# A change to a kernel

A Trainium2 kernel in raw Bass. Each change is traced through the code before it is run; then its result is given, and at the end why.

## The inputs

From the reference program:

~~~python
kernel_name = 'mk_adaln_d2_jaxref_r8_e407d8'
~~~

The reference program's inputs, by name, type and shape:

~~~text
L0_attn_x: float32 [2, 1024, 256]
L0_attn_W_key: float32 [64, 256]
L0_attn_W_value: float32 [64, 256]
L0_attn_W_output: float32 [256, 64]
L0_attn_W_shift: float32 [256, 256]
L0_attn_gate: float32 [256]
L0_attn_time_decay: float32 [64]
L0_attn_time_first: float32 [64]
L0_attn_ln_gamma: float32 [256]
L0_attn_ln_beta: float32 [256]
L0_ffn_router_w: float32 [256, 16]
L0_ffn_gate_w: float32 [16, 256, 96]
L0_ffn_up_w: float32 [16, 256, 96]
L0_ffn_down_w: float32 [16, 96, 256]
L0_c: float32 [2, 256]
L0_wmod: float32 [256, 1536]
L1_attn_attn_norm_w: float32 [256]
L1_attn_q_w: float32 [256, 256]
L1_attn_k_w: float32 [256, 256]
L1_attn_v_w: float32 [256, 512]
L1_attn_g_w: float32 [256, 512]
L1_attn_o_w: float32 [512, 256]
L1_attn_gnorm_w: float32 [64]
L1_attn_mlp_norm_w: float32 [256]
L1_attn_gate_w: float32 [256, 1408]
L1_attn_down_w: float32 [704, 256]
L1_ffn_wq_gate: int32 [704, 256]
L1_ffn_s_gate: float32 [704]
L1_ffn_wq_up: int32 [704, 256]
L1_ffn_s_up: float32 [704]
L1_ffn_wq_down: int32 [256, 704]
L1_ffn_s_down: float32 [256]
L1_c: float32 [2, 256]
L1_wmod: float32 [256, 1536]
~~~

## The kernel

This version passes the check below. Parts that the changes do not touch are left out, as marked.

~~~python
from contextlib import ExitStack
import numpy as np
import concourse.bass as bass
from concourse import mybir
F32 = mybir.dt.float32
F32R = mybir.dt.float32r
I32 = mybir.dt.int32
U32 = mybir.dt.uint32
ALU = mybir.AluOpType
ACT = mybir.ActivationFunctionType
AX = mybir.AxisListType
P = 128
B, T, D = 2, 1024, 256
J = T // P
KC = D // P
S = 64
E, FE = 16, 96
# ... lines 18 to 20 left out
NT = 2 * B * T // P + E - 1
ROWS = NT * P
H, DK, DV = 8, 32, 64
HV = H * DV
INTER = 704
IG = 2
IW = INTER // IG
HC = (INTER + P - 1) // P
RC = P // IG
MODS = 6
# ... lines 31 to 34 left out
class Signal:
    def __init__(self, sem, per_turn, ahead=False):
        self.sem, self.per_turn, self.ahead = sem, per_turn, ahead
        self.base = per_turn if ahead else 0
    def now(self, turn, k=0):
        return turn * self.per_turn + (self.base + k + 1)
    def before(self, turn, k=0):
# ... lines 42 to 58 left out
def f32(ap):
    return ap.bitcast(F32)
def product3(nc, out, terms, first=True, last=True):
# ... lines 62 to 67 left out
class Memory(dict):
    def __init__(self, nc, stack, phase="", where=None):
        self.nc, self.stack, self.phase = nc, stack, phase
        self.where = {} if where is None else where
    def tile(self, name, shape, dt):
        self.where[self.phase + name] = (self.nc.sbuf_base + 31) // 32 * 32
        return self.stack.enter_context(self.nc.sbuf_tensor(self.phase + name, [P] + list(shape), dt))
    def over(self, host, name, shape, skip=0, dt=F32):
        self[name] = self.nc.alloc_sbuf_tensor_at(self.phase + name, [P] + list(shape), dt, offset=self.where[host] + skip)
        return self[name]
    def add(self, name, shape, dt=F32):
        self[name] = self.tile(name, shape, dt)
        return self[name]
    def pair(self, name, shape):
        self[name] = [self.tile(f"{name}_{x}", shape, F32R) for x in ("hi", "lo")]
        return self[name]
    def slots(self, names, shape, n, dt=F32):
        for name in names:
            self[name] = [self.tile(f"{name}{s}", shape, dt) for s in range(n)]
    def pair_slots(self, names, shape, n):
        for name in names:
            self[name] = [[self.tile(f"{name}{s}_{x}", shape, F32R) for x in ("hi", "lo")] for s in range(n)]
def flat(ap):
    return ap.rearrange("p a b -> p (a b)")
# ... lines 92 to 104 left out
def build(nc, a, out):
    with ExitStack() as ctx:
        bank = [ctx.enter_context(nc.psum_tensor(f"bank{i}", [P, 512], F32)) for i in range(8)]
        live = []
        def sem(name):
            live.append(nc.alloc_semaphore(name=name))
            return live[-1]
# ... lines 112 to 115 left out
        where = {}
        keep = Memory(nc, ctx, where=where)
# ... lines 118 to 139 left out
        with ExitStack() as early:
            lay0 = Memory(nc, early, where=where)
            lay0.add("w0", [W0N])
            lay0.add("decay", [1])
            lay0.add("ln_col", [2, KC])
            lay0.add("neg_u", [S])
            lay0.add("w_exp", [E, EW])
# ... lines 147 to 155 stand in the diff
        keep.pair("w_mlp", [KC, 2 * INTER])
        keep.pair("w_mlp_down", [HC, D])
        keep.add("r2", [B, J, D])
        with ExitStack() as tmp:
            retention(nc, sem, a, bank, keep, Memory(nc, tmp, "ret_", where), slot_out)
        keep.pair("w_ffn", [KC, 2 * INTER])
        keep.pair("w_ffn_down", [HC, D])
        with ExitStack() as tmp:
            gated_mlp(nc, sem, a, bank, keep, Memory(nc, tmp, "mlp_", where), ("mlp", "ffn"), out)
# ... lines 165 to 173 left out
def opening(nc, sem, a, bank, keep, lay0, m, slot_in, slot_out):
    H2, GT = J // 2, 2 * B
    GROUPS = ((0, 2), (2, 2), (4, 2), (6, 1), (7, 1))
    G = len(GROUPS)
    LAST = [t + n - 1 for t, n in GROUPS]
    CHOOSE, PLACE = 5, 6
    END = J + 5
    w0 = lay0["w0"]
# ... lines 182 to 188 stand in the diff
    m["rows"] = [m["all_rows"], m["all_rows"]]
    m.add("sign", [D])
    m.add("pick", [B, P])
# ... lines 192 to 209 left out
    for name, n in (("x", 2 * B), ("mix", B), ("res", B)):
        m.slots([name + "_stats"], [n, 6], 2)
        m.slots([name + "_mv"], [n, 2], 2)
# ... lines 213 to 233 stand in the diff
    m.add("pages", [E], I32)
    for name in ("grown", "reach", "ahead", "further", "worth"):
        m.add(name, [E])
    m.add("numbers", [2])
    m.add("zeros", [D])
    def signal(name, per_turn=1):
        return Signal(sem("front_" + name), per_turn)
    x_var, x_rstd, x_shift, xn, xT, feat = (signal(n) for n in ("x_var", "x_rstd", "x_shift", "xn", "xT", "feat"))
    xT.per_turn = B
    mixed, mix_var, mix_rstd, mix_shift, mn, mT, mfeat = (signal(n) for n in (
        "mixed", "mix_var", "mix_rstd", "mix_shift", "mn", "mT", "mfeat"))
# ... lines 245 to 252 stand in the diff
    numbers, numbers_turned, tabled = (sem(f"front_{n}") for n in ("numbers", "numbers_turned", "table"))
    v_steps, p_steps = sem("front_v_steps"), sem("front_p_steps")
    c_in, ident_in, small, weights_in, c_tanh, gate_tanh, exps, silu, picked, w0_ready, out_scaled = (sem(n) for n in (
        "c_loaded", "ident_loaded", "small_loaded", "weights_loaded", "c_tanh_done", "gate_tanh_done", "exps_done", "silu_ready",
        "pick_ready", "w0_ready", "out_weights_scaled"))
    wmod_in = [sem(f"wmod_loaded{n}") for n in range(3)]
    x_loaded = [sem(f"x_loaded{t}") for t in range(H2)]
    rows_done, rows_copied, rows_ready, cols_done, cols_copied, wide_done, wide_copied = (sem(n) for n in (
        "rows_product", "rows_copied", "rows_ready", "columns_product", "columns_copied", "rows_repeated", "rows_kept"))
    x_in = [sem(f"slots_loaded{s}") for s in range(AHEAD)]
# ... lines 263 to 268 stand in the diff
    def AT(b): return bank[5 if b == 0 else 1][:, 0:D]
    def wide(g): return GROUPS[g][1] * B
    def tokens(g): return slice(GROUPS[g][0], GROUPS[g][0] + GROUPS[g][1])
# ... lines 272 to 279 stand in the diff
    def x_tile(t, b, h): return keep["x"][:, b, t + h * H2, :]
# ... lines 281 to 291 stand in the diff
    def Y(i): return bank[6 + i % 2]
    down_parts = [(e, f0, n) for e in range(E) for f0, n in ((0, min(FE, P - e * FE % P)), (P - e * FE % P, e * FE % P + FE - P)) if n > 0]
    n_loaded = 2 * KC * (J // 2) + len(down_parts)
    with nc.Block() as block:
        @block.sync
        def _(sp):
            sp.dma_start(m["c_col"][:], a["c"]).then_inc(c_in, 16)
            sp.dma_start(m["wmod"][0][:, :, 0:2 * D], a["wmod"][0][:, :, 0:2 * D]).then_inc(wmod_in[0], 16)
# ... lines 300 to 303 left out
            sp.dma_start(m["wmod"][0][:, :, 2 * D:MODS * D], a["wmod"][0][:, :, 2 * D:MODS * D]).then_inc(wmod_in[1], 16)
            sp.dma_start(m["iota"][:], a["iota"].partition_broadcast(P)).then_inc(iota_in, 16)
            w, q_n = lay0["w_exp"], E // (J // 2)
            for q in range(J // 2):
                for h, name in enumerate(("w_gate", "w_up")):
                    for c in range(KC):
                        first = (2 * c + h) * FE
# ... lines 311 to 316 left out
            sp.dma_start(m["wmod"][1][:], a["wmod"][1]).then_inc(wmod_in[2], 16)
            sp.wait_ge(rows_done, 2)
            sp.wait_ge(cols_done, 1)
            for name in ("w_qkvg", "w_o"):
                full = lay0[name + "_raw"]
                for k in range(full.shape[1]):
                    sp.dma_start(full[:, k].rearrange("p (j n) -> p j n", j=J), a[name][:, :, k].rearrange("j p n -> p j n")).then_inc(raw_in, 16)
            sp.wait_ge(ready, 3)
            sp.dma_start(slot_in.rearrange("(i p) d -> p i d", p=P), m["zeros"][:].unsqueeze(1).to_broadcast([P, NT, D])).then_inc(zeroed, 16)
# ... lines 326 to 331 left out
        def _(pool):
# ... lines 333 to 339 left out
            def scatter(t):
                pool.wait_ge(slots_out.sem, slots_out.now(group(t)))
# ... lines 342 to 351 left out
            nc.gpsimd.memset(m["ones"][:], 1.0).then_inc(ready, 1)
            nc.gpsimd.memset(m["zeros"][:], 0.0)
            for name in ("limit", "offset"):
                nc.gpsimd.memset(m[name][0][:], 0.0)
            nc.gpsimd.memset(m["numbers"][:], 0.0)
            nc.gpsimd.memset(m["base"][0][:], 0.0).then_inc(ready, 1)
            nc.gpsimd.iota(m["row_number"][:], [[0, 1]], base=0, channel_multiplier=P).then_inc(ready, 1)
            pool.wait_ge(ready, 3)
            nc.gpsimd.affine_select(out=m["before"][:], in_=m["ones"][:], pattern=[[1, P]], compare_op=ALU.is_ge, fill=0.0,
                                    base=-1, channel_multiplier=-1).then_inc(ready, 1)
            for t in range(H2):
                rsqrt(t, "x", x_var, x_rstd)
            for k in range(END + 1):
# ... lines 365 to 370 left out
            for t in range(END - 7, J):
                scatter(t)
# ... lines 373 to 395 stand in the diff
        @block.vector
        def _(v):
# ... lines 398 to 425 left out
            def silu_of_c():
# ... lines 427 to 431 left out
                    last = nc.vector.tensor_copy(m["pick"][0:B, b, :], keep["ident"][0:B, b:b + 1].to_broadcast([B, P]))
                last.then_inc(picked, 1)
            def columns(l):
                v.wait_ge(cols_done, l + 1)
                kept, n = cols_kept(l), 2 * B
                nc.vector.tensor_copy(kept[:, 0:n], cols_bank(l)[:, 0:n])
                nc.vector.tensor_scalar(kept[:, n:2 * n], cols_bank(l)[:, n:2 * n], 1.0, None, ALU.add).then_inc(cols_copied, 1)
# ... lines 439 to 444 left out
                nc.vector.tensor_scalar(keep["norm16"][:], keep["norm_cols"][:], float(D) ** 0.5, None, ALU.mult)
                nc.vector.tensor_scalar(keep["gnorm4"][:], keep["gnorm_col"][:], float(DV) ** 0.5, None, ALU.mult)
# ... lines 447 to 453 left out
            def finish_rows(l):
                v.wait_ge(rows_copied, 2 * l + 2)
                rows, sign = m["rows"][l][0:B], m["sign"][0:B]
                last = nc.vector.tensor_scalar(rows[:, SCALED[l], :], rows[:, SCALED[l], :], 1.0, None, ALU.add)
                for n in GATES[l]:
                    gate = rows[:, n, :]
                    step(nc.vector.tensor_scalar(sign, gate, 0.0, 2.0, ALU.is_ge, ALU.mult))
                    step(nc.vector.tensor_scalar(sign, sign, 1.0, None, ALU.subtract))
                    step(nc.vector.tensor_tensor(gate, gate, sign, ALU.mult))
                    step(nc.vector.scalar_tensor_tensor(gate, gate, MIN_GATE, sign, ALU.max, ALU.mult))
                v.sem_inc(rows_ready, 1)
            def output_weights():
                v.wait_ge(wide_copied, B)
# ... lines 467 to 488 left out
            def add_attention(j):
# ... lines 490 to 494 left out
                v.sem_inc(attn_used.sem, 1)
                moments(j % 2, "res", [keep["x"][:, b, j, :] for b in range(B)], res_var)
            def modulated(j):
# ... lines 498 to 500 left out
                v.wait_ge(wide_copied, 2 * B)
# ... lines 502 to 508 left out
                    last = nc.vector.scalar_tensor_tensor(m["h"][:, j, b, :], centred[:, b, :], rstd[:, b:b + 1], keep["mlp_shift_scale"][:, b, 0, :],
                                                          ALU.mult, ALU.add)
# ... lines 511 to 521 stand in the diff
                nc.vector.tensor_tensor(m["lead"][s][:, 0:n], best[:, :, 0:1].rearrange("p n a -> p (n a)"),
                                        best[:, :, 1:2].rearrange("p n a -> p (n a)"), ALU.subtract).then_inc(lead.sem, 1)
# ... lines 524 to 540 stand in the diff
                v.wait_ge(counts.sem, counts.now(g))
                step(nc.vector.tensor_scalar(m["pages"][:], CNT, float(P - 1), None, ALU.add))
                step(nc.vector.tensor_scalar(m["pages"][:], m["pages"][:], -P, None, ALU.bitwise_and))
                step(nc.vector.tensor_copy(limit[1 - s][:], m["pages"][:]))
                nc.vector.tensor_tensor(m["reach"][:], limit[1 - s][:], offset[s][:], ALU.add)
# ... lines 546 to 550 left out
                step(nc.vector.tensor_tensor(offset[1 - s][:], offset[s][:], m["further"][:], ALU.add))
            def place(g):
                s, n = g % 2, wide(g)
                where, later = m["position"][s][:, 0:n], m["later"][s][:, 0:n]
# ... lines 555 to 571 stand in the diff
                    nc.vector.tensor_scalar(keep["weight"][:, k, tokens(g), :].rearrange("p t b -> p (t b)"), m["lead_th"][s][:, 0:n],
# ... lines 573 to 579 stand in the diff
                step(nc.vector.tensor_copy(m["row"][:], m["row_number"][:]))
            def make_table():
                step(nc.vector.tensor_scalar(flat(m["passed"][:]), flat(m["ends"][:]), m["row"][:], None, ALU.is_le))
                step(nc.vector.tensor_tensor(m["passed"][:], m["passed"][:], over_tiles(m["worth"][:], G), ALU.mult))
                nc.vector.tensor_reduce(m["numbers"][:, 0:1], flat(m["passed"][:]), AX.X, ALU.add).then_inc(numbers, 1)
                v.wait_ge(numbers_turned, 1)
                nc.vector.tensor_copy(lay0["table"][0:2, :], TAB).then_inc(tabled, 1)
# ... lines 587 to 597 left out
            finish_rows(0)
            constants()
# ... lines 600 to 605 stand in the diff
                    moments_of_mixed(k - 1)
                if k == 2:
# ... lines 608 to 611 left out
                    key_argument(k - 2)
                if 0 <= k - 1 < J:
# ... lines 614 to 638 stand in the diff
                for n in range(2):
                    act.wait_ge(rows_done, 2 * l + n + 1)
                    nc.scalar.copy(flat(m["rows"][l][0:B, 2 * n:2 * n + 2, :]), rows_bank(l, n)[0:B, :]).then_inc(rows_copied, 1)
            def keep_wide(numbers):
                for n in numbers:
                    act.wait_ge(wide_done, n + 1)
                    nc.scalar.copy(wide_to[n], wide_bank(n)[:]).then_inc(wide_copied, 1)
# ... lines 646 to 653 left out
            def mixed_normalized(j):
                s = j % 2
                act.wait_ge(mix_shift.sem, mix_shift.now(j))
                for b in range(B):
                    last = nc.scalar.activation(m["mn"][s][:, b, :], MIXED[:, b * D:(b + 1) * D], ACT.Identity, bias=m["mix_shift"][s][:, b:b + 1],
                                                scale=m["mix_rstd"][s][:, b:b + 1])
                last.then_inc(mn.sem, 1)
            def mixed_features(j):
# ... lines 662 to 665 left out
                last.then_inc(mfeat.sem, 1)
# ... lines 667 to 673 left out
            def turned_h(j):
                act.wait_ge(hT.sem, hT.now(j))
                nc.scalar.copy(flat(m["hT"][j % 2][:]), HT[:]).then_inc(h_copied.sem, 1)
            def lead_of(g):
                act.wait_ge(lead.sem, lead.now(g))
                n = wide(g)
                nc.scalar.activation(m["lead_th"][g % 2][:, 0:n], m["lead"][g % 2][:, 0:n], ACT.Tanh, scale=0.5).then_inc(lead_tanh.sem, 1)
# ... lines 681 to 687 left out
            nc.scalar.activation(m["c_th"][:], m["c_col"][:], ACT.Tanh, scale=0.5).then_inc(c_tanh, 1)
            act.dma_start(w0[:, KV:OUT0], a["w_kv"]).then_inc(weights_in, 16)
            act.dma_start(w0[:, ROUT:W0N], a["router"]).then_inc(weights_in, 16)
            act.dma_start(lay0["ln_col"][:], a["ln_cols"]).then_inc(small, 16)
# ... lines 692 to 696 left out
            nc.scalar.activation(m["gate_th"][:], m["gate_bc"][:], ACT.Tanh, scale=0.5).then_inc(gate_tanh, 1)
            nc.scalar.activation(m["u_exp"][:], m["u_bc"][:], ACT.Exp).then_inc(exps, 1)
            nc.scalar.activation(lay0["decay"][:], m["dec_raw"][:], ACT.Exp).then_inc(exps, 1)
            for k in range(END + 1):
# ... lines 701 to 714 left out
                    key_exp(k - 2)
                if 0 <= k - 1 < J:
# ... lines 717 to 726 stand in the diff
            def expert_silu(i):
                act.wait_ge(e_gu.sem, e_gu.now(i))
                if i >= 2:
                    act.wait_ge(e_hid.sem, e_hid.now(i - 2))
                nc.scalar.activation(m["e_silu"][i % 2][:], GU(i)[:, 0:FE], ACT.Silu).then_inc(e_silu.sem, 1)
            def expert_result(i):
                act.wait_ge(e_down.sem, e_down.now(i))
# ... lines 734 to 739 stand in the diff
                if 0 <= k - 4 < NT:
# ... lines 741 to 746 stand in the diff
                for i in range(4):
                    n = (0, 6)[l] + i
                    for k in range(KC):
                        last = nc.tensor.matmul(cols_bank(l)[:, i * B:(i + 1) * B], m["wmod"][l][:, k, n * P:(n + 1) * P], m["c_silu"][:, l, k, :],
                                                start=(k == 0), stop=(k == KC - 1))
                last.then_inc(cols_done, 1)
            def mod_rows(l):
                parts = (((0, 2 * D, 4 * D),), ((0, 4 * D, 6 * D),)) if l == 0 else (((0, 0, 2 * D),), ((0, 2 * D, 3 * D), (D, 5 * D, 6 * D)))
                for n, part in enumerate(parts):
                    for at, i0, i1 in part:
                        for k in range(KC):
                            last = nc.tensor.matmul(rows_bank(l, n)[0:B, at:at + i1 - i0], m["c_silu"][:, l, k, :], m["wmod"][l][:, k, i0:i1],
                                                    start=(k == 0), stop=(k == KC - 1))
                    last.then_inc(rows_done, 1)
            def repeat_gates(l):
                pe.wait_ge(rows_ready, l + 1)
# ... lines 763 to 775 stand in the diff
                if t:
                    pe.wait_ge(feat.sem, feat.now(t - 1))
# ... lines 778 to 795 left out
            def turn_mixed(j):
                pe.wait_ge(mn.sem, mn.now(j))
                if j:
                    pe.wait_ge(mfeat.sem, mfeat.now(j - 1))
# ... lines 800 to 802 left out
            def key_value(j):
                pe.wait_ge(mfeat.sem, mfeat.now(j))
# ... lines 805 to 808 left out
                        last = nc.tensor.matmul(KVS[:, b * P:(b + 1) * P], m["mfeat"][j % 2][:, c, b, :], w0[:, KV + c * P:KV + (c + 1) * P],
                                                start=(c == 0), stop=(c == KC - 1))
                last.then_inc(kv.sem, 1)
            def turn_wkv(j):
                pe.wait_ge(wkv.sem, wkv.now(j))
                nc.tensor.transpose(ST, flat(m["wkv"][j % 2][:]), keep["ident"][:]).then_inc(turned.sem, 1)
            def attention(j):
                pe.wait_ge(scanned.sem, scanned.now(j))
                if j:
                    pe.wait_ge(attn_used.sem, attn_used.now(j - 1))
                else:
                    pe.wait_ge(feat.sem, feat.now(H2 - 1))
                    pe.wait_ge(out_scaled, 1)
                    pe.wait_ge(wide_copied, 2 * B)
# ... lines 823 to 826 left out
            def turn_h(j):
                pe.wait_ge(h.sem, h.now(j))
                if j:
                    pe.wait_ge(h_copied.sem, h_copied.now(j - 1))
                for n in range(B * KC):
                    last = nc.tensor.transpose(HT[:, n * P:(n + 1) * P], m["h"][:, j, n // KC, n % KC * P:(n % KC + 1) * P], keep["ident"][:])
                last.then_inc(hT.sem, 1)
            def router(j):
                g = group(j)
                pe.wait_ge(h_copied.sem, h_copied.now(j))
                if g and j == GROUPS[g][0]:
                    pe.wait_ge(scores_in.sem, scores_in.now(g - 1))
                for b in range(B):
                    for c in range(KC):
                        last = nc.tensor.matmul(LG(g)[:, (j - GROUPS[g][0]) * B + b, :], m["hT"][j % 2][:, b * KC + c, :],
# ... lines 842 to 861 stand in the diff
            mod_columns(0)
            pe.wait_ge(ident_in, 16)
            for k in range(END + 1):
# ... lines 865 to 868 left out
                if k == 0:
                    pe.wait_ge(wmod_in[1], 16)
# ... lines 871 to 877 left out
                if k == 1:
                    repeat_gates(0)
                if k == 2:
                    repeat_shifts(0)
                if 0 <= k - 3 < J:
# ... lines 883 to 903 stand in the diff
                pe.wait_ge(x_in[i % AHEAD], 16 * (i // AHEAD + 1))
                if i >= 2:
# ... lines 906 to 919 left out
            def expert_down(i, expert):
# ... lines 921 to 923 left out
                nc.tensor.matmul(Y(i)[:, 0:D], m["e_h"][i % 2][0:FE, :], lay0["w_exp"][0:FE, bass.ds(expert, 1), EC:EW].rearrange("p e f -> p (e f)"),
                                 start=True, stop=True).then_inc(e_down.sem, 1)
            experts = []
# ... lines 927 to 933 stand in the diff
                    experts.append(nc.tensor.value_load(lay0["table"][0:1, k:k + 1], min_val=0, max_val=E - 1))
                if 0 <= k - 1 < NT:
                    expert_gate_up(k - 1, experts[k - 1])
                if 0 <= k - 2 < NT:
# ... lines 938 to 943 stand in the diff
        self.nc, self.codes, self.w_in, self.w_down = nc, codes, w_in, w_down
        self.src, self.src_down = a["w_" + which], a[f"w_{which}_down"]
        self.raws = [m.add(f"{name}_raw{n}", [HC * P], I32 if codes else F32) for n in range(2)]
        self.scaled_out = m.add(f"{name}_full", [HC * P]) if codes else None
        self.loaded = [sem(f"{name}_loaded{n}") for n in range(2)]
        self.scaled = Signal(sem(f"{name}_scaled"), 1)
        self.hi, self.lo = Signal(sem(f"{name}_hi"), 1), Signal(sem(f"{name}_lo"), 1)
    def full(self, t):
# ... lines 952 to 963 left out
    def moves(self, t):
        raw = self.view(self.raws[t % 2], t)
        if t < HC:
            cut = 2 * INTER // J
            for which in range(2):
                for g in range(IG):
                    at = (which * IG + g) * self.width(t)
# ... lines 971 to 976 left out
        raw = raw.rearrange("p k (a n) -> p k a n", a=J // 2)
        last = IW - (HC - 1) * RC
        for g in range(IG):
            for j in range(HC - 1):
                yield raw[g * RC:(g + 1) * RC, j], parts[j % 2 * RC:(j % 2 + 1) * RC, g * 3 + j // 2]
            at = RC + g * last
            yield raw[at:at + last, HC - 1], parts[RC:RC + last, g * 3 + 2]
    def clear(self, v):
        for raw in self.raws:
            self.nc.vector.memset(raw[:, (HC - 1) * P:HC * P], 0).then_inc(self.lo.sem, 1)
    def load(self, sp, t):
        sp.wait_ge(self.lo.sem, max(t + 1, 2))
# ... lines 989 to 992 left out
    def scale(self, v, t):
        v.wait_ge(self.lo.sem, t + 2)
        v.wait_ge(self.loaded[t % 2], self.arrived_at(t))
        self.nc.vector.tensor_scalar(self.view(self.full(t), t), self.view(self.raws[t % 2], t), ZERO_POINT, None,
                                     ALU.subtract).then_inc(self.scaled.sem, 1)
    def take_hi(self, act, t):
# ... lines 999 to 1002 left out
        self.nc.scalar.copy(self.target(t)[0], self.view(self.full(t), t)).then_inc(self.hi.sem, 1)
    def take_lo(self, v, t):
        hi, lo = self.target(t)
        v.wait_ge(self.hi.sem, self.hi.now(t))
        self.nc.vector.tensor_tensor(lo, self.view(self.full(t), t), f32(hi), ALU.subtract).then_inc(self.lo.sem, 1)
    def done(self):
        return self.PIECES + 2
def gated_mlp(nc, sem, a, bank, keep, m, kinds, out):
# ... lines 1011 to 1031 left out
    def signal(name, per_turn=1):
        return Signal(sem("gated_" + name), per_turn)
# ... lines 1034 to 1049 left out
    half = slice(P // 2, P)
# ... lines 1051 to 1053 left out
    with nc.Block() as block:
        @block.sync
        def _(sp):
            last_rows = IW - (HC - 1) * RC
            for g in range(IG):
                for which in range(2):
# ... lines 1060 to 1062 left out
                    at = which * RC + g * last_rows
                    sp.dma_start(m["s_in"][at:at + last_rows, which, HC - 1:HC], scales[(HC - 1) * RC:IW].unsqueeze(1)).then_inc(ready, 16)
# ... lines 1065 to 1074 left out
        def _(pool):
            step = Steps(pool, p_steps)
            def hidden_low(g):
# ... lines 1078 to 1082 left out
                nc.gpsimd.tensor_tensor(m["h"][1][part, j, :], m["hid"][g % 2][part, :], f32(m["h"][0][part, j, :]),
                                        ALU.subtract).then_inc(h_lo.sem, 1)
# ... lines 1085 to 1100 left out
        def _(v):
# ... lines 1102 to 1119 left out
            def features_low(i):
                v.wait_ge(f_hi.sem, f_hi.now(i))
                hi, lo = m["f"][i % 2]
                if kind(i) == "mlp":
                    for c in range(KC):
                        last = nc.vector.scalar_tensor_tensor(lo[:, c, :], XT(c)[:], keep["norm16"][:, 1, c:c + 1], f32(hi[:, c, :]),
                                                              ALU.mult, ALU.subtract)
# ... lines 1127 to 1129 left out
            def features(i):
                v.wait_ge(xT.sem, xT.now(i))
                for c in range(KC):
                    for s in range(B):
                        cols = slice(s * 2 * P, (s + 1) * 2 * P)
                        scale, shift = mod_col[:, 4 * KC + c, s:s + 1], mod_col[:, 3 * KC + c, s:s + 1]
# ... lines 1136 to 1149 left out
            def gates_of(i):
                rows = [gate_row[:, s, 0, :] if kind(i) == "mlp" else m["ffn_gate"][:, s, :] for s in range(B)]
# ... lines 1152 to 1201 left out
        def _(act):
# ... lines 1203 to 1208 left out
            def features(i):
                hi = m["f"][i % 2][0]
# ... lines 1211 to 1218 left out
            def gate(g):
# ... lines 1220 to 1224 left out
                nc.scalar.activation(m["sil"][g % 2][hidden(j), :], GU(g)[0][src, :], ACT.Silu,
                                     scale=1.0 if kind(i) == "mlp" else m["s_in"][src, 0, j:j + 1]).then_inc(silu.sem, 1)
# ... lines 1227 to 1249 left out
        def _(pe):
# ... lines 1251 to 1269 left out
            def down_from(g):
# ... lines 1271 to 1275 left out
                for n in range(2 * B):
                    last = product3(nc, Y(n // 2)[:, n % 2 * D:(n % 2 + 1) * D],
                                    [([x[part, j, n * P:(n + 1) * P] for x in m["h"]], [w[part, j, :] for w in keep[f"w_{kind(i)}_down"]])],
                                    first=j == 0 and n % 2 == 0, last=j == HC - 1)
# ... lines 1280 to 1292 left out
def retention(nc, sem, a, bank, keep, m, slot_out):
    NS, HG = B, H // 4
# ... lines 1295 to 1318 left out
    def signal(name, per_turn=NS):
        return Signal(sem("ret_" + name), per_turn)
# ... lines 1321 to 1324 left out
    scores, copied_a, copied_v, masked = (signal(n) for n in ("scores", "copied_act", "copied_dve", "masked"))
# ... lines 1326 to 1332 left out
    slots = range(NS)
# ... lines 1334 to 1338 left out
    with nc.Block() as block:
        @block.sync
        def _(sp):
# ... lines 1342 to 1350 left out
        def _(pool):
# ... lines 1352 to 1384 left out
            def mask(t, s):
                pool.wait_ge(copied_a.sem, copied_a.now(t, s))
                w = score_view(m["work"][s])[:, :, 0:2, :]
                nc.gpsimd.affine_select(out=w, in_=w, pattern=[[0, HG], [0, 2], [1, P]], compare_op=ALU.is_ge, fill=0.0,
                                        base=0, channel_multiplier=-1).then_inc(masked.sem, 1)
# ... lines 1390 to 1392 left out
            nc.gpsimd.affine_select(out=m["causal"][:], in_=m["causal"][:], pattern=[[0, HG], [1, P]], compare_op=ALU.is_ge, fill=0.0,
                                    base=0, channel_multiplier=-1).then_inc(zeroed, 1)
# ... lines 1395 to 1796 left out
~~~

## The check

Each version is built for the chip and then run in the instruction-level simulator with its race detector on. The run must end, and the outputs must be finite and agree with the reference within bounds. A version can fail by a data race, a semaphore race, a deadlock, NaN or inf, wrong values, a read of memory that it has not written, or a refusal by the build. The simulator fills memory that was never written with NaN and refuses most reads of bytes that still belong to an earlier tile.

## Change 1, to the kernel above

~~~diff
--- before.py
+++ after.py
@@ -147,9 +147,8 @@
             lay0.add("table", [P], I32)
             lay0.add("chosen", [2, J * B, E])
             lay0.add("slot_value", [2, J * B])
-            for name, raw in (("w_qkvg", "hi"), ("w_o", "lo")):
-                lay0.over(f"{name}_{raw}", name + "_raw", keep[name][1].shape[1:])
-                lay0.over(name + "_lo", name + "_full", keep[name][1].shape[1:])
+            for name in ("w_qkvg", "w_o"):
+                lay0.over(name + "_lo", name + "_raw", keep[name][1].shape[1:])
             with ExitStack() as tmp:
                 opening(nc, sem, a, bank, keep, lay0, Memory(nc, tmp, "front_", where), slot_in, slot_out)
             forget()
@@ -182,7 +181,7 @@
     AHEAD, BACK = 6, 4
     SCALED = (2, 1)
     GATES, SHIFTS = ((0, 3), (2, 3)), (1, 0)
-    m["wmod"] = [m.over(f"w_qkvg_{x}", f"wmod{l}", [KC, MODS * D]) for l, x in enumerate(("hi", "lo"))]
+    m["wmod"] = [m.over(f"w_qkvg_{x}", f"wmod{l}", [KC, MODS * D]) for l, x in enumerate(("lo", "hi"))]
     for name in ("c_col", "c_th", "c_sum", "c_silu"):
         m.add(name, [2, KC, B])
     m.add("all_rows", [4, D])
@@ -213,21 +212,18 @@
         m.slots([name + "_ve", name + "_rstd", name + "_shift"], [n], 2)
     m.add("spare", [64])
     spares = iter(range(64))
-    m.slots(["scores"], [GT, E], 2)
     m.slots(["best"], [GT, 8], 2)
     m.slots(["index"], [GT, 8], 2, U32)
     m.slots(["place"], [GT, 2], 2)
     m.slots(["lead", "lead_th"], [GT], 2)
-    m.slots(["member", "position", "later"], [GT, E], 2)
-    m.slots(["pick_first", "pick_second"], [GT, E], 2)
+    m.slots(["member", "position", "later", "earlier"], [GT, E], 2)
+    m.slots(["picked"], [2 * GT, E], 2)
     m.slots(["group_sum", "base"], [E], 2)
     for name in ("ones", "before"):
         m.add(name, [P])
     m.add("iota", [E])
     m.add("row_number", [1], I32)
     m.add("row", [1])
-    for name in ("steps128", "above"):
-        m.add(name, [E, E])
     for name in ("ends", "passed"):
         m.add(name, [G, E])
     m.slots(["limit", "offset"], [E], 2)
@@ -245,8 +241,9 @@
     kv, kth, karg, kexp, wkv, turned, scanned = (signal(n) for n in ("kv", "kth", "karg", "kexp", "wkv", "wkv_turned", "scanned"))
     attn, attn_used, res_var, res_rstd, h, hT, h_copied = (signal(n) for n in (
         "attn", "attn_used", "res_var", "res_rstd", "h", "hT", "h_copied"))
-    logits, scores_in, lead, lead_tanh, member_of, counted, position, position_in, slots_out = (signal(n) for n in (
-        "logits", "scores_in", "lead", "lead_tanh", "member", "counted", "position", "position_in", "slots"))
+    logits, scores_in, lead, lead_tanh, counted, position, position_in, slots_out = (signal(n) for n in (
+        "logits", "scores_in", "lead", "lead_tanh", "counted", "position", "position_in", "slots"))
+    split = sem("front_high_halves")
     iota_in, ready, scattered, loaded, raw_in, zeroed = (sem(f"front_{n}") for n in (
         "iota_in", "ready", "scattered", "experts_in", "qkvg_in", "rows_zeroed"))
     counts = signal("counts")
@@ -263,6 +260,12 @@
     y_stored = [sem(f"slots_stored{s}") for s in range(BACK)]
     e_xT, e_f, e_gu, e_silu, e_hid, e_hT, e_h, e_down, e_y = (Signal(sem("experts_" + n), 1) for n in (
         "xT", "f", "gate_up", "silu", "hid", "hid_T", "h", "down", "y_out"))
+    W_PARTS = [(name, k, n) for name in ("w_qkvg", "w_o") for k in range(keep[name][0].shape[1]) for n in range(0, keep[name][0].shape[2], D)]
+    SPLIT_AT = [12 + 2 * n for n in range(len(W_PARTS))]
+    def part_of(i):
+        name, k, n = W_PARTS[i]
+        hi, lo = (x[:, k, n:n + D] for x in keep[name])
+        return lay0[name + "_raw"][:, k, n:n + D], hi, lo, keep["norm16"][:, 0, k:k + 1] if name == "w_qkvg" else keep["gnorm4"][:]
     def XT(b): return bank[b]
     MIXED, TURNED, KVS, HT = bank[2], bank[3], bank[4], bank[6]
     ST = bank[4][:, 2 * P:3 * P]
@@ -272,8 +275,7 @@
     def group(t): return max(g for g in range(G) if GROUPS[g][0] <= t)
     def of_group(ps, g): return ps[:, 0:wide(g) * E].rearrange("p (n e) -> p n e", e=E)
     def LG(g): return of_group(bank[7], g)
-    def PS(g): return of_group(bank[0], g)
-    CNT, TAB = bank[0][:, GT * E:GT * E + E], bank[7][0:2, 384:384 + P]
+    PS, CNT, TAB = bank[0][:, 0:E], bank[0][:, E:2 * E], bank[7][0:2, 384:384 + P]
     def over_tiles(ap, n=GT): return ap.unsqueeze(1).to_broadcast([P, n, E])
     def chosen(k, g): return lay0["chosen"][:, k, GROUPS[g][0] * B:GROUPS[g][0] * B + wide(g), :]
     feat_of = m["feat"][:].rearrange("p c b (h t) n -> p c b h t n", h=2)
@@ -281,11 +283,11 @@
     def means(mv): return mv[:, :, 0:1].rearrange("p n a -> p (n a)")
     def variances(mv): return mv[:, :, 1:2].rearrange("p n a -> p (n a)")
     def rows_bank(l, n): return bank[(5, 6)[n] if l == 0 else (3, 2)[n]]
-    def wide_bank(n): return bank[(5, 6, 5, 6, 5, 4, 2, 3)[n]]
+    def wide_bank(n): return bank[(5, 6, 5, 6, 0, 1, 2, 3)[n]]
     def cols_bank(l): return bank[7 if l == 0 else 1][:, 384:384 + 4 * B]
     def cols_kept(l): return keep[f"mod_col{l}"][:, (0, 3 * KC)[l]:(0, 3 * KC)[l] + 4, :].rearrange("p n b -> p (n b)")
     wide_to = [flat(keep["gate_row0"][:, b]) for b in range(B)] + [flat(keep["mlp_shift_scale"][:, b]) for b in range(B)]
-    wide_to += [flat(keep["gate_row1"][:, b]) for b in range(B)] + [flat(keep["shift_scale"][:, b]) for b in range(B)]
+    wide_to += [flat(keep["shift_scale"][:, b]) for b in range(B)] + [flat(keep["gate_row1"][:, b]) for b in range(B)]
     def EX(i): return bank[i % 2]
     def GU(i): return bank[2 + i % 2]
     def EH(i): return bank[4 + i % 2]
@@ -373,23 +375,7 @@
             def store(i):
                 pool.wait_ge(e_y.sem, e_y.now(i))
                 pool.dma_start(slot_out[i * P:(i + 1) * P, :], m["yout"][i % BACK][:]).then_inc(y_stored[i % BACK], 16)
-            at = 8
-            for i in range(at):
-                store(i)
-            pool.wait_ge(rows_done, 4)
-            pool.wait_ge(cols_done, 2)
-            pool.wait_ge(raw_in, 16 * (KC + HV // P))
-            for name, columns in (("w_qkvg", lambda k: keep["norm16"][:, 0, k:k + 1]), ("w_o", lambda k: keep["gnorm4"][:])):
-                hi, lo = keep[name]
-                for k in range(hi.shape[1]):
-                    full, half = lay0[name + "_full"][:, k], hi[:, k]
-                    step(nc.gpsimd.tensor_scalar(full, lay0[name + "_raw"][:, k], columns(k), 1.0, ALU.mult, ALU.mult))
-                    step(nc.gpsimd.tensor_copy(half, full))
-                    nc.gpsimd.tensor_tensor(lo[:, k], full, f32(half), ALU.subtract)
-                    for _ in range(2):
-                        store(at)
-                        at += 1
-            for i in range(at, NT):
+            for i in range(NT):
                 store(i)
             for s in range(BACK):
                 pool.wait_ge(y_stored[s], 16 * len(range(s, NT, BACK)))
@@ -511,11 +497,10 @@
                 last.then_inc(h.sem, 1)
             def choose(g):
                 s, n = g % 2, wide(g)
-                scores, best, index, place = (m[x][s][:, 0:n] for x in ("scores", "best", "index", "place"))
-                member = m["member"][s][:, 0:n]
+                best, index, place = (m[x][s][:, 0:n] for x in ("best", "index", "place"))
+                member, earlier = m["member"][s][:, 0:n], m["earlier"][s][:, 0:n]
                 v.wait_ge(logits.sem, logits.now(LAST[g]))
-                step(nc.vector.tensor_copy(scores, LG(g)))
-                v.sem_inc(scores_in.sem, 1)
+                scores = LG(g)
                 for i in range(n):
                     last = nc.vector.max(best[:, i, :], scores[:, i, :])
                 step(last)
@@ -524,17 +509,19 @@
                 for i in range(n):
                     last = nc.vector.max_index(index[:, i, :], best[:, i, :], scores[:, i, :])
                 step(last)
+                v.sem_inc(scores_in.sem, 1)
                 step(nc.vector.tensor_copy(place, index[:, :, 0:2]))
                 for k in range(2):
                     last = nc.vector.tensor_tensor(chosen(k, g), over_tiles(m["iota"][:], n), place[:, :, k:k + 1].to_broadcast([P, n, E]), ALU.is_equal)
                 step(last)
                 step(nc.vector.tensor_tensor(member, chosen(0, g), chosen(1, g), ALU.add))
-                v.sem_inc(member_of.sem, 1)
                 step(nc.vector.tensor_reduce(m["group_sum"][s][:], member.rearrange("p n e -> p e n"), AX.X, ALU.add))
                 if g:
-                    v.wait_ge(position.sem, position.now(g - 1))
                     v.wait_ge(counts.sem, counts.now(g - 1))
                 nc.vector.tensor_tensor(m["base"][1 - s][:], m["base"][s][:], m["group_sum"][s][:], ALU.add).then_inc(counted.sem, 1)
+                step(nc.vector.tensor_copy(earlier[:, 1:n], member[:, 0:n - 1]))
+                for i in range(2, n):
+                    step(nc.vector.tensor_tensor(earlier[:, i], earlier[:, i], earlier[:, i - 1], ALU.add))
             def new_pages(g):
                 s = g % 2
                 limit, offset = m["limit"], m["offset"]
@@ -555,17 +542,17 @@
                 value = lay0["slot_value"][:, :, GROUPS[g][0] * B:GROUPS[g][0] * B + n]
                 new_pages(g)
                 v.wait_ge(position.sem, position.now(g))
-                nc.vector.tensor_tensor(where, PS(g), over_tiles(m["offset"][s][:], n), ALU.add)
-                step(nc.vector.tensor_tensor(later, PS(g), over_tiles(m["limit"][s][:], n), ALU.is_ge))
+                within = m["earlier"][s][:, 0:n]
+                step(nc.vector.tensor_tensor(within, within, over_tiles(PS, n), ALU.add))
                 v.sem_inc(position_in.sem, 1)
+                nc.vector.tensor_tensor(where, within, over_tiles(m["offset"][s][:], n), ALU.add)
+                step(nc.vector.tensor_tensor(later, within, over_tiles(m["limit"][s][:], n), ALU.is_ge))
                 step(nc.vector.tensor_tensor(later, later, over_tiles(m["further"][:], n), ALU.mult))
                 step(nc.vector.tensor_tensor(where, where, later, ALU.add))
-                for k, name in enumerate(("first", "second")):
-                    last = nc.vector.tensor_tensor(m["pick_" + name][s][:, 0:n], chosen(k, g), where, ALU.mult)
-                step(last)
-                for k, name in enumerate(("first", "second")):
-                    last = nc.vector.tensor_reduce(value[:, k], m["pick_" + name][s][:, 0:n], AX.X, ALU.add)
-                step(last)
+                both_of = m["picked"][s][:, 0:2 * n].rearrange("p (k n) e -> p k n e", k=2)
+                step(nc.vector.tensor_tensor(both_of, lay0["chosen"][:, :, GROUPS[g][0] * B:GROUPS[g][0] * B + n, :],
+                                             where.unsqueeze(1).to_broadcast([P, 2, n, E]), ALU.mult))
+                step(nc.vector.tensor_reduce(value, both_of, AX.X, ALU.add))
                 nc.vector.tensor_copy(keep["slot"][:, :, tokens(g), :].rearrange("p k t b -> p k (t b)"), value).then_inc(slots_out.sem, 1)
                 v.wait_ge(lead_tanh.sem, lead_tanh.now(g))
                 for k, half in enumerate((0.5, -0.5)):
@@ -573,7 +560,6 @@
                                             half, 0.5, ALU.mult, ALU.add)
             def constants():
                 v.wait_ge(iota_in, 16)
-                nc.vector.tensor_scalar(m["steps128"][:], m["iota"][:].unsqueeze(1).to_broadcast([P, E, E]), float(P), None, ALU.mult)
                 step(nc.vector.tensor_scalar(m["worth"][:], m["iota"][:], float(E - 1), -float(E), ALU.is_equal, ALU.mult))
                 step(nc.vector.tensor_scalar(m["worth"][:], m["worth"][:], 1.0, None, ALU.add))
                 v.wait_ge(ready, 3)
@@ -600,6 +586,8 @@
             for k in range(END + 1):
                 if 0 <= k - 3 < J:
                     scan(k - 3)
+                if k - PLACE in LAST:
+                    place(LAST.index(k - PLACE))
                 if 0 <= k - 4 < J:
                     modulated(k - 4)
                 if 0 <= k - 1 < J:
@@ -614,25 +602,28 @@
                     shift(k - 1, "mix", mix_rstd, mix_shift)
                 if 0 <= k - 2 < J:
                     weighted_value(k - 2)
-                if k - PLACE in LAST:
-                    place(LAST.index(k - PLACE))
                 if k - CHOOSE in LAST:
                     choose(LAST.index(k - CHOOSE))
-                if k == END - 1:
-                    finish_rows(1)
-                    columns(1)
             make_table()
+            finish_rows(1)
+            columns(1)
             def expert_product(i):
                 v.wait_ge(e_silu.sem, e_silu.now(i))
                 nc.vector.tensor_tensor(m["e_hid"][i % 2][:], m["e_silu"][i % 2][:], GU(i)[:, FE:2 * FE], ALU.mult).then_inc(e_hid.sem, 1)
             def expert_hidden(i):
                 v.wait_ge(e_hT.sem, e_hT.now(i))
                 nc.vector.tensor_copy(m["e_h"][i % 2][0:FE, :], EH(i)[0:FE, 0:P]).then_inc(e_h.sem, 1)
+            def split_low(n):
+                v.wait_ge(split, n + 1)
+                raw, hi, lo, by = part_of(n)
+                nc.vector.scalar_tensor_tensor(lo, raw, by, f32(hi), ALU.mult, ALU.subtract)
             for k in range(NT + 3):
                 if 0 <= k - 1 < NT:
                     expert_product(k - 1)
                 if 0 <= k - 2 < NT:
                     expert_hidden(k - 2)
+                if k - 1 in SPLIT_AT:
+                    split_low(SPLIT_AT.index(k - 1))
         @block.scalar
         def _(act):
             def copy_rows(l):
@@ -717,10 +708,7 @@
                     mixed_normalized(k - 1)
                 if k - CHOOSE in LAST:
                     lead_of(LAST.index(k - CHOOSE))
-                if k == END - 3:
-                    copy_rows(1)
-                if k == END:
-                    keep_wide(range(2 * B, 4 * B))
+            copy_rows(1)
             def expert_features(i):
                 act.wait_ge(e_xT.sem, e_xT.now(i))
                 nc.scalar.copy(flat(m["e_f"][i % 2][:]), EX(i)[:, 0:D]).then_inc(e_f.sem, 1)
@@ -734,6 +722,13 @@
                 if i >= BACK:
                     act.wait_ge(y_stored[i % BACK], 16 * (i // BACK))
                 nc.scalar.copy(m["yout"][i % BACK][:], Y(i)[:, 0:D]).then_inc(e_y.sem, 1)
+            def split_high(n):
+                if n == 0:
+                    act.wait_ge(raw_in, 16 * (KC + HV // P))
+                    act.wait_ge(rows_done, 4)
+                    act.wait_ge(cols_done, 2)
+                raw, hi, lo, by = part_of(n)
+                nc.scalar.activation(hi, raw, ACT.Identity, scale=by).then_inc(split, 1)
             for k in range(NT + 4):
                 if k < NT:
                     expert_features(k)
@@ -741,6 +736,9 @@
                     expert_result(k - 4)
                 if 0 <= k - 1 < NT:
                     expert_silu(k - 1)
+                if k in SPLIT_AT:
+                    split_high(SPLIT_AT.index(k))
+            keep_wide(range(2 * B, 4 * B))
         @block.tensor
         def _(pe):
             def mod_columns(l):
@@ -763,13 +761,16 @@
                 pe.wait_ge(picked, 1)
                 for b in range(B):
                     for n, which in enumerate(GATES[l]):
-                        last = nc.tensor.matmul(wide_bank(4 * l + b)[:, n * D:(n + 1) * D], m["pick"][0:B, b, :], m["rows"][l][0:B, which, :],
+                        last = nc.tensor.matmul(wide_bank(5 * l + b + l)[:, n * D:(n + 1) * D], m["pick"][0:B, b, :], m["rows"][l][0:B, which, :],
                                                 start=True, stop=True)
                     last.then_inc(wide_done, 1)
             def repeat_shifts(l):
+                pe.wait_ge(rows_ready, l + 1)
+                pe.wait_ge(picked, 1)
                 for b in range(B):
-                    pe.wait_ge(wide_copied, 4 * l + (b + 1 if l == 0 else 1 if b else 0))
-                    nc.tensor.matmul(wide_bank(4 * l + B + b)[:], m["pick"][0:B, b, :], flat(m["rows"][l][0:B, SHIFTS[l]:SHIFTS[l] + 2, :]),
+                    if l == 0:
+                        pe.wait_ge(wide_copied, b + 1)
+                    nc.tensor.matmul(wide_bank(2 * l + B + b)[:], m["pick"][0:B, b, :], flat(m["rows"][l][0:B, SHIFTS[l]:SHIFTS[l] + 2, :]),
                                      start=True, stop=True).then_inc(wide_done, 1)
             def turn_x(t):
                 pe.wait_ge(xn.sem, xn.now(t))
@@ -842,20 +843,14 @@
                                                 w0[:, ROUT + c * E:ROUT + (c + 1) * E], start=(c == 0), stop=(c == KC - 1))
                 last.then_inc(logits.sem, 1)
             def positions(g):
-                s, n = g % 2, wide(g)
+                s = g % 2
                 if g == 0:
                     pe.wait_ge(ready, 4)
                 else:
                     pe.wait_ge(position_in.sem, position_in.now(g - 1))
-                pe.wait_ge(member_of.sem, member_of.now(g))
-                out, member = PS(g), m["member"][s]
-                nc.tensor.matmul(out, m["before"][:], member[:, 0:n], start=True, stop=False, skip_group_check=True)
-                for i in range(n - 1):
-                    nc.tensor.matmul(out[:, i + 1:n, :], m["ones"][:], over_tiles(member[:, i, :], n - 1 - i), start=False, stop=False,
-                                     skip_group_check=True)
-                nc.tensor.matmul(out, m["ones"][:], over_tiles(m["base"][s][:], n), start=False, stop=True, skip_group_check=True
-                                 ).then_inc(position.sem, 1)
                 pe.wait_ge(counted.sem, counted.now(g))
+                nc.tensor.matmul(PS, m["before"][:], m["group_sum"][s][:], start=True, stop=False)
+                nc.tensor.matmul(PS, m["ones"][:], m["base"][s][:], start=False, stop=True).then_inc(position.sem, 1)
                 nc.tensor.matmul(CNT, m["ones"][:], m["base"][1 - s][:], start=True, stop=True).then_inc(counts.sem, 1)
             pe.wait_ge(silu, 1)
             pe.wait_ge(wmod_in[0], 16)
@@ -883,21 +878,19 @@
                     attention(k - 3)
                 if 0 <= k - 2 < J:
                     key_value(k - 2)
+                if 0 <= k - 4 < J - 1:
+                    turn_h(k - 4)
                 if 0 <= k - 5 < J:
                     router(k - 5)
-                if k - PLACE in LAST:
-                    positions(LAST.index(k - PLACE))
-                if 0 <= k - 4 < J:
+                if k - CHOOSE in LAST:
+                    positions(LAST.index(k - CHOOSE))
+                if k - 4 == J - 1:
                     turn_h(k - 4)
-                if k == END - 3:
-                    pe.wait_ge(wmod_in[2], 16)
-                    pe.wait_ge(mfeat.sem, mfeat.now(J - 1))
-                    mod_rows(1)
-                    pe.wait_ge(attn_used.sem, attn_used.now(J - 1))
-                    mod_columns(1)
-            pe.wait_ge(rows_copied, 4)
-            repeat_gates(1)
-            repeat_shifts(1)
+            pe.wait_ge(wmod_in[2], 16)
+            pe.wait_ge(mfeat.sem, mfeat.now(J - 1))
+            mod_rows(1)
+            pe.wait_ge(attn_used.sem, attn_used.now(J - 1))
+            mod_columns(1)
             pe.wait_ge(numbers, 1)
             nc.tensor.transpose(TAB, m["numbers"][:], keep["ident"][:]).then_inc(numbers_turned, 1)
             def turn_rows(i):
@@ -927,7 +920,7 @@
             pe.wait_ge(tabled, 1)
             pe.wait_ge(loaded, 16 * n_loaded)
             pe.wait_ge(cols_copied, 2)
-            pe.wait_ge(wide_copied, 4 * B)
+            pe.wait_ge(rows_copied, 4)
             for k in range(NT + 3):
                 if k < NT:
                     turn_rows(k)
@@ -938,6 +931,8 @@
                     turn_hidden(k - 2)
                 if 0 <= k - 3 < NT:
                     expert_down(k - 3, experts[k - 3])
+            repeat_shifts(1)
+            repeat_gates(1)
 class Cut:
     PIECES = HC + 2
     def __init__(self, nc, sem, m, a, name, which, w_in, w_down, codes):
~~~

### Trace

1. Hunks in order.
- 147: `w_qkvg_raw`/`w_o_raw` now lie on the `_lo` halves; the `_full` tiles go.
- 182: `wmod[0]` goes on `w_qkvg_lo`, `wmod[1]` on `w_qkvg_hi`.
- 213: tiles `scores`, `pick_*`, `steps128`, `above` go; `earlier` and `picked` come.
- 245: semaphore `member_of` goes, `split` comes.
- 263: `W_PARTS`, `SPLIT_AT`, `part_of`.
- 272, 281: `PS` becomes one [P,E] slice of bank 0; `wide_bank` has banks 0, 1 in place of 5, 4 in its entries 4, 5, and `wide_to` is reordered.
- 373: Pool's weight scaling goes, only stores stay.
- 511, 524, 555: `choose` reads `LG(g)` in PSUM and builds `earlier`; `place` adds `PS` to it and uses `picked`.
- 573, 600, 614: `steps128` write goes; `place` moves earlier in the turn; `finish_rows(1)`, `columns(1)` follow the table; `split_low` added.
- 717, 734, 741: `copy_rows(1)` after the loop, `split_high`, late `keep_wide`.
- 763 to 943: PE repeats, positions, `turn_h`, l=1 products and waits move.

2. Do the new weight overlays clash? `wmod[0]` and the raw weights share `w_qkvg_lo`. SP waits `rows_done, 2` and `cols_done, 1` before the raw DMAs, so the l=0 products have read `wmod[0]`. `wmod[1]` sits in `hi`; `split_high` first writes there after `act.wait_ge(rows_done, 4)` and `act.wait_ge(cols_done, 2)`. Closed by those two waits. Raw arrival is 16*(2+4)=96, the full total of six DMAs, so no partial count is used.

3. Does the split count agree? `W_PARTS` holds 2*6 parts of `w_qkvg` and 4 of `w_o`, 16 in all; `SPLIT_AT` is 12, 14, ..., 42. NT = 32+15 = 47, so ACT's loop to k=50 and DVE's to k=49 reach all of them. DVE waits `split, n + 1` before `scalar_tensor_tensor(lo, raw, by, f32(hi), ...)`, which overwrites `raw` in place with an identical pattern. It has two SBUF tensor inputs over all 128 partitions, so the same start quadrant. ACT's `raw` read precedes its `split` increment. Closed.

4. Do the repeats land where `keep_wide` reads? For l=1, shifts use `wide_bank(2+2+b)` = 4, 5, banks 0, 1; gates use `wide_bank(5+b+1)` = 6, 7, banks 2, 3. `wide_done` goes 4 to 5, 6 for shifts, then 7, 8 for gates. `wide_to[4:6]` is `shift_scale`, `wide_to[6:8]` is `gate_row1`. They agree. PE issues them after `expert_down(46)`. PE must first have filled EH(46), which follows the chain `e_xT`, `e_f`, `e_gu`, `e_silu`, `e_hid`; ACT's `EX` read and the two `GU` reads precede it. The exact waits of `turn_hidden` are in left-out lines; `e_hid` exists only after the GU reads.

5. Do banks 1, 2, 3 survive the move of the l=1 products? PE waits `mfeat.now(J - 1)` before banks 3, 2 and `attn_used.now(J - 1)` before bank 1. Before the experts reuse them it waits `cols_copied, 2` and `rows_copied, 4`. ACT's `copy_rows(1)` needs only `rows_done`, and DVE's `finish_rows(1)` needs only `rows_copied`; no cycle. The shared `all_rows` is rewritten only after `rows_done` 3, issued by PE after the l=0 repeats read it. The Trainium skill's tensor engine page says matmuls complete in program order, so this closes.

6. Can `positions` now deadlock at k = 5+LAST? LAST = [1, 3, 5, 6, 7]. First trip, k=6: PE does `turn_h(2)`, `router(1)`, `positions(0)`, which waits `counted(0)`. DVE's `choose(0)` at k=6 needs `logits` of router(1), already issued. Middle, k=11: `positions(3)` waits `position_in(2)`; DVE runs `place(2)` at k=11 before `choose(3)`, using `positions(2)` from k=10. Last, k=12: `positions(4)` waits `place(3)`, also ahead of `choose(4)`. No cycle among the printed waits.

7. Does `turn_h` before `router` endanger `m["hT"][j % 2]`? `turn_h(j)` at k=j+4 follows `router(j-2)` of turn k-1 on PE. ACT copies into that slot after `hT.now(j)`, hence after its last reader. Closed.

8. Is `LG` read while rewritten? `scores_in` is incremented after `step(last)` of `max_index`, and the next group's first router waits `scores_in.now(g - 1)`. Closed.

9. Are `group_sum` and `base` ordered? `choose(g)` rewrites `group_sum[s]` last read by `positions(g-2)`; `choose(g-1)` already waited `counts.now(g-2)`. `base[1-s]` is written after `counts.now(g-1)`. In bank 0, `CNT` starts a new group only after the `PS` group ended, and the PSUM page says `first_mm` clears bits, not data. Closed.

10. Who writes every byte of `earlier`? The tile is [4,16] fp32, two slots, a new name. Writers: `tensor_copy(earlier[:, 1:n], member[:, 0:n - 1])`, then for i in 2..n-1 `earlier[:, i] += earlier[:, i - 1]`. For g=0, n=4: row 1 = member 0, row 2 = members 0+1, row 3 = members 0+1+2. Row 0 receives nothing.

11. Is row 0 read? `place`: `within = m["earlier"][s][:, 0:n]`, then `tensor_tensor(within, within, over_tiles(PS, n), ALU.add)`. Rows 0 to 3 are read, at k=7 for g=0. Is it cleared elsewhere? Pool's printed memsets cover `ones`, `zeros`, `limit[0]`, `offset[0]`, `numbers`, `base[0]`. No added line clears `earlier`, and unchanged lines belong to a program in which `m["earlier"]` did not exist. The slot is a separately allocated tile, so no other name is meant to fill it. Row 0 is unwritten.

12. Could zero-filled memory have hidden it? The simulator's fill is NaN. Even with zeros, the in-place add at g=0 leaves the old `PS` in row 0 of slot 0, so g=2 (again s=0) would start from a stale prefix. Downstream, row 0 goes to `where`, to `picked` (multiplied by one-hot, which does not remove NaN), to `value`, then to `keep["slot"]` as the scatter index. The fault is certain on every schedule.

13. Are the other new operands legal? `both_of` is [P,2,n,E], matching `chosen` and the broadcast `where`; `tensor_reduce` gives [P,2,n], the shape of `value`. DVE's `max`/`max_index` take one PSUM tensor each. SBUF use shrinks: `picked` equals the two `pick_*` tiles, `earlier` replaces `scores`, and 2 KiB of `steps128` and `above` goes. No refusal shows.

14. Ranking: the overlay, bank and wait changes hold on the printed lines. The one certain fault is `place(0)` reading `earlier[0][:, 0]` before anything has written it. It comes before the scatter, so the forecast is a refusal for reading never-written memory; the same bytes could instead be reported as NaN.

Verdict before the run: it reads memory that it has not written, or goes out of bounds (chance of passing: 4 in 100).

### Result

The version read memory that it had not written, or went out of bounds.

~~~text
RuntimeError: Attempt to read data for sbuf tensor front_earlier0 (id: 139) accessed memory that's partially uninitialized
~~~

## Trying a fix

Steps 10 to 12 found it. The message's `front_earlier0` is `m["earlier"][0]` under the `front_` prefix, partially uninitialized because row 0 has no writer. `place` also adds `PS` in place, so while that add stays in place, a repair must zero row 0 for every group, not once.

~~~diff
--- before.py
+++ after.py
@@ -520,4 +520,5 @@
                     v.wait_ge(counts.sem, counts.now(g - 1))
                 nc.vector.tensor_tensor(m["base"][1 - s][:], m["base"][s][:], m["group_sum"][s][:], ALU.add).then_inc(counted.sem, 1)
+                nc.vector.memset(earlier[:, 0:1], 0.0)
                 step(nc.vector.tensor_copy(earlier[:, 1:n], member[:, 0:n - 1]))
                 for i in range(2, n):
~~~

Each `choose(g)` now zeroes row 0 and copies rows 1 to n-1, so `place(g)` reads only fresh prefixes. The memset is on the Vector engine ahead of a stepped copy, and `place(g-2)` has finished with the slot. No semaphore count or space changes. The remaining risk is a second fault in the relocated weight splits, repeats or bank reuse, partly in left-out lines; the printed waits make that less likely. Chance of passing: 82 in 100.

The patched version passed the check.

The run confirms that row 0 was the only fault the check found; the patched version was not run on a chip. The memset cures it: each `choose(g)` supplies the zero prefix afresh, so the in-place sum in `place` carries nothing over. It adds one small Vector instruction per group, five in all, and takes back no part of the change. The run took the moved banks, waits and splits together, so none is proven alone.

## Why change 1 failed

The deciding rule, that never-written bytes may as a rule not be read, comes from the check and the message. Before the change no prefix tile existed: the first matmul of `positions`, with `start=True`, wrote all n rows of `PS(g)`, and `place` read them there.

A chip would be harmed too. The leftover of row 0 enters `where` and then `keep["slot"]`, and even if SBUF held zeros, the in-place sum spoils group 2.

The trace in hindsight. The forecast was right, by the true cause. Steps 10 and 11 decided it, and they hold. Step 4 leans on left-out lines of `turn_hidden`. Step 11 needs no left-out line, since unchanged code cannot write a tile that the earlier program did not have, and the message agrees with it.

The patched version runs clean with the moved banks and waits of steps 2 to 9. The stale prefix of step 12 cannot arise there, although the sum is still made in place, since `choose` clears row 0 and rewrites rows 1 to n-1 for every group.

To carry over. When a change builds an exclusive prefix by a copy shifted by one row, check who writes the first row. If the tile is later updated in place, check also that the row is reset before its slot is used again.
